# A change to a kernel

A Trainium2 kernel in raw Bass. Each change is traced through the code before it is run; then its result is given, and at the end why.

## The inputs

The reference program's inputs, by name, type and shape:

~~~text
x: float32 [8, 256, 320]
ctx_768: float32 [8, 77, 192]
L0_xattn_Wq: float32 [320, 320]
L0_xattn_Wk: float32 [192, 320]
L0_xattn_Wv: float32 [192, 320]
L0_xattn_Wq_ca: float32 [4, 320]
L0_xattn_Wk_ca: float32 [192, 320]
L0_xattn_Wv_ca: float32 [192, 320]
L0_xattn_Wout: float32 [320, 320]
L0_xattn_b_out: float32 [320]
L1_xattn_Wq: float32 [320, 320]
L1_xattn_Wk: float32 [192, 320]
L1_xattn_Wv: float32 [192, 320]
L1_xattn_Wo: float32 [320, 320]
L1_xattn_bo: float32 [320]
~~~

## The kernel

This version passes the check below. Parts that the changes do not touch are left out, as marked.

~~~python
import concourse.bass as bass
from concourse import mybir
from contextlib import ExitStack
import numpy as np
B, SQ, H = 8, 256, 320
CTX, CAD, T = 77, 192, 4
QT = SQ // 128
CK = CAD // 2
XG = [112, 112, 96]
HEADS0, D0, KEYS0 = 8, 40, CTX - T
HG0 = [3, 3, 2]
G0 = [h * D0 for h in HG0]
HEADS1, D1, KEYS1 = 20, 16, CTX
HG1 = [7, 7, 6]
TILES0 = [2, 2, 2]
TILES1 = [5, 5, 4]
T0, T1 = sum(TILES0), sum(TILES1)
V0C, V1C = 3 * D0 + 3, 7 * D1 + 7
CCOL = HEADS0 * CAD
NC = CCOL // 128
PAIRS = HEADS0 // 2
HT = HEADS0 * T
SCALE0, SCALE1 = float(D0) ** -0.5, float(D1) ** -0.5
JOBS_A, JOBS_B = 32, 24
USES_A, USES_B = JOBS_A // 4, JOBS_B // 4
A_Q01, A_Q2G, A_CS, A_SM, A_M, A_ST, A_CT, A_CU, A_U, A_S2, A_TR, A_EX, A_O = (
    0, 1, 2, 8, 11, 12, 15, 21, 23, 26, 27, 28, 29)
B_Q, B_SM, B_M, B_ST, B_O, B_U = 0, 2, 10, 12, 19, 21
def pieces(heads, keys):
    out = []
    for h in range(heads):
        k = 0
        while k < keys:
            tile, row = divmod(h * keys + k, 128)
            n = min(keys - k, 128 - row)
            out.append((h, k, n, tile, row))
            k += n
    return out
def offsets(sizes):
    return [sum(sizes[:i]) for i in range(len(sizes))]
TO0, TO1, HO0, HO1, GO0, XO = (offsets(s) for s in (TILES0, TILES1, HG0, HG1, G0, XG))
VT = [(o, min(128, B * CTX - o)) for o in range(0, B * CTX, 128)]
def v_pieces(keys):
    out = []
    for tile, (o, n) in enumerate(VT):
        for b in range(B):
            lo, hi = max(o, b * CTX), min(o + n, b * CTX + keys)
            if lo < hi:
                out.append((tile, lo - o, hi - lo, b, lo - b * CTX))
    return out
def v_loads(hg, keys, tiles):
    full = [n * keys // 128 for n in hg]
    rest = [n * keys % 128 for n in hg]
    out = [(128, g, 1, 0, full[g]) for g in range(3) if full[g] > 1] or [(128, 0, 3, 0, 1)]
    return out + [(rest[0], 0, 2, full[0], 1), (rest[2], 2, 1, full[2], 1)]
LOADS0, LOADS1 = v_loads(HG0, KEYS0, TILES0), v_loads(HG1, KEYS1, TILES1)
N_V0, N_V1 = 16 * len(LOADS0), 16 * len(LOADS1)
SMALL = {"ident": 128, "head0": 3, "head1": 7, "head8": 3 * HEADS0, "head96": HEADS0, "vhead0": T0 * 3, "vhead1": T1 * 7}
WIDE = {"wq1": H, "b0": 1, "b1": 1}
SPLIT = {"wq0": H, "wca": 3 * HT, "wo1": H}
def constants():
    c = {}
    c["ident"] = np.eye(128)
    head0 = np.zeros((128, 3))
    head1 = np.zeros((128, 7))
    head8 = np.zeros((128, 3, HEADS0))
    for r in range(120):
        head0[r, r // D0] = 1
    for r in range(112):
        head1[r, r // D1] = 1
    for g in range(3):
        for r in range(G0[g]):
            head8[r, g, HO0[g] + r // D0] = 1
    head96 = np.zeros((128, HEADS0))
    for i in range(3 * HT):
        head96[i, i % HT // T] = 1
    c["head0"], c["head1"], c["head8"], c["head96"] = head0, head1, head8.reshape(128, -1), head96
    for name, hg, to, ho, keys, tiles, cols, d in (("0", HG0, TO0, HO0, KEYS0, T0, V0C, D0), ("1", HG1, TO1, HO1, KEYS1, T1, V1C, D1)):
        sel = np.zeros((HEADS0 if name == "0" else hg[0], tiles, 128))
        v = np.zeros((128, tiles, cols))
        for g in range(3):
            for h, _, n, tile, row in pieces(hg[g], keys):
                sel[h + (ho[g] if name == "0" else 0), to[g] + tile, row:row + n] = 1
                v[row:row + n, to[g] + tile, hg[g] * d + h] = 1
        c["sel" + name], c["vone" + name] = sel.reshape(len(sel), -1), v.reshape(128, -1)
        mask = np.zeros((128, tiles, hg[0]))
        for g in range(3):
            for h, _, n, tile, row in pieces(hg[g], keys):
                mask[row:row + n, to[g] + tile, h] = 1
        c["vhead" + name] = mask.reshape(128, -1)
    expand = np.zeros((96, 2, SQ))
    for q, ch in enumerate(np.linspace(0, CAD - 1, SQ).astype(np.int64)):
        expand[ch % 96, ch // 96, q] = 1
    c["expand"] = expand.reshape(96, -1)
    spread = np.zeros((128, 2, 112))
    for i, heads in enumerate((HG1[0], HG1[2])):
        for r in range(heads * D1):
            spread[heads * D1 + r // D1, i, r] = 1
    c["spread1"] = spread.reshape(128, -1)
    c["small"] = np.concatenate([c.pop(n) for n in SMALL], axis=1)
    return {k: np.ascontiguousarray(v, dtype=np.float32) for k, v in c.items()}
def xattn_kernel(nc, t):
    f32, f32r = mybir.dt.float32, mybir.dt.float32r
    ALU, ACT, AX = mybir.AluOpType, mybir.ActivationFunctionType, mybir.AxisListType.X
    es = ExitStack()
    with es:
        def sb(name, shape, dt=f32):
            return es.enter_context(nc.sbuf_tensor(name, shape, dt))
        def sem(name):
            return es.enter_context(nc.semaphore(name))
        small = sb("small", [128, sum(SMALL.values())])
        o = offsets(list(SMALL.values()))
        ident, head0, head1, head8, head96, vhead0, vhead1 = (small[:, a:a + n] for a, n in zip(o, SMALL.values()))
        head8 = head8.rearrange("p (g h) -> p g h", g=3)
        vhead0, vhead1 = vhead0.rearrange("p (a h) -> p a h", h=3), vhead1.rearrange("p (a h) -> p a h", h=7)
        expand = sb("expand", [96, 2, SQ])
        spread1 = sb("spread1", [128, 2, 112])
        wide = sb("wide", [112, 3, sum(WIDE.values())])
        o = offsets(list(WIDE.values()))
        wq1, bias0, bias1 = (wide[:, :, a:a + n] for a, n in zip(o, WIDE.values()))
        whi = sb("whi", [112, 3, sum(SPLIT.values())], f32r)
        wlo = sb("wlo", [112, 3, sum(SPLIT.values())], f32r)
        o = offsets(list(SPLIT.values()))
        wq0, wca, wo1 = ([w[:, :, a:a + n] for w in (whi, wlo)] for a, n in zip(o, SPLIT.values()))
        bias0, bias1 = (w.rearrange("p g o -> p (g o)") for w in (bias0, bias1))
        wo0 = sb("wo0", [128, 3, H])
        enc = sb("enc", [CK, 2, B, CTX])
        kt0hi = sb("kt0hi", [120, 3, B, KEYS0], f32r)
        kt0lo = sb("kt0lo", [120, 3, B, KEYS0])
        kt1hi = sb("kt1hi", [112, 3, B, KEYS1], f32r)
        kt1lo = sb("kt1lo", [112, 3, B, KEYS1])
        k2t = sb("k2t", [120, 3, B * T])
        v2t = sb("v2t", [120, 3, B * T])
        ca = sb("ca", [3 * HT, B, CAD], f32r)
        xt = sb("xt", [112, 3, SQ])
        xthi = sb("xthi", [112, 3, SQ], f32r)
        xtlo = sb("xtlo", [112, 3, SQ], f32r)
        xres = sb("xres", [112, 3, SQ])
        xkeys = sb("xkeys", [128, QT, HEADS0, 64])
        cast = sb("cast", [97, CCOL], f32r)
        gst = sb("gst", [97, SQ], f32r)
        q0hi = sb("q0hi", [120 + HEADS0, 3, SQ], f32r)
        q0lo = sb("q0lo", [120, 3, SQ], f32r)
        q1hi = sb("q1hi", [119, 3, SQ], f32r)
        q1lo = sb("q1lo", [112, 3, SQ], f32r)
# ... lines 146 to 173 left out
        hsc = sb("hsc", [128, PAIRS, CAD])
        wk2b = sb("wk2b", [128, PAIRS, HT])
        s2t = sb("s2t", [HT, CAD])
        mx2 = sb("mx2", [96, 2 * HEADS0])
        sh2 = sb("sh2", [96, 2 * HEADS0, T])
# ... lines 179 to 184 left out
        def inside(buf, at=0):
            flat = buf if len(buf.shape) == 2 else buf[:, :, :].rearrange("p a n -> p (a n)")
            return flat[0:CK, at:at + 2 * H].rearrange("p (j n) -> p j n", j=2)
        p1flat = p1[:, :, :].rearrange("p a q -> p (a q)")
        kt1flat = kt1lo[:, :, :, :].rearrange("p g b k -> p (g b k)")
        wk0, wv0, wkca, wvca = inside(kt1flat), inside(kt1flat, 2 * H), inside(x1), inside(x1res)
        split_cols = 3 * sum(SPLIT.values())
        w_whole = p1flat[0:112, 0:split_cols]
        wk1, wv1 = inside(p1flat, split_cols), inside(p1flat, split_cols + 2 * H)
        wq0t = v1[0:120, :, :].rearrange("p a c -> p (a c)")[:, 0:3 * PAIRS * 128].rearrange("p (g n) -> p g n", g=3)
        k2bd, v2bd = rb, u1
        ca_whole = p0[0:3 * HT, :, :].rearrange("p a q -> p (a q)")
        vstage = pc[:, :, :].rearrange("p a n -> p (a n)")[:, 0:5 * H].rearrange("p (a n) -> p a n", a=5)
        wk2 = p1[:, 0:4, :]
        v2w = p1flat[:, 4 * SQ:4 * SQ + 2 * H].rearrange("p (a n) -> p a n", a=2)
        bank = [es.enter_context(nc.psum_tensor(f"bank{i}", [128, 512], f32)) for i in range(8)]
        def dram(name, shape, dt=f32):
            return nc.dram_tensor(name, shape, dt, kind="Internal").ap()
        sel_d = [dram("sel0_scratch", (HEADS0, T0 * 128)), dram("sel1_scratch", (7, T1 * 128))]
        v0_d = dram("v0_scratch", (B, HEADS0, KEYS0, D0))
        v1_d = dram("v1_scratch", (B, HEADS1, KEYS1, D1))
        wk2_d = dram("wk2_scratch", (B, 128, PAIRS, HT))
        v2w_d = dram("v2w_scratch", (B, HT, H))
        mtc_d = dram("mtc_scratch", (NC, 128))
        den0_d, r0_d = (dram(n, (HG0[0], 3, SQ)) for n in ("den0_scratch", "rec0_scratch"))
# ... lines 210 to 215 left out
        kv0_in, kv1_in, kvca_in, wq0t_in = (sem(n) for n in ("kv0_weights_loaded", "kv1_weights_loaded", "kvca_weights_loaded", "wq0t_loaded"))
        wsplit_in, ca_in, small_in, wide_in, wo0_in, expand_in, vones_in = (
            sem(n) for n in ("split_weights_loaded", "ca_loaded", "small_loaded", "wide_loaded", "wo0_loaded", "expand_loaded", "value_ones_loaded"))
        sel_copied = sem("sel_copied")
        sel_ready = sem("sel_loaded")
        ones_stored = sem("missing_heads_ones_stored")
        setup_full = sem("setup_bank_full")
        setup_copied, setup_k_split, k_hi_step = sem("setup_bank_copied"), sem("setup_k_split"), sem("setup_k_hi")
        init_dve = sem("dve_buffers_initialised")
        init_pool = sem("pool_buffers_initialised")
        ca_split, whi_ready, wlo_ready = sem("ca_split"), sem("weights_high_ready"), sem("weights_low_ready")
        xthi_ready, xtlo_ready = sem("xthi_ready"), sem("xtlo_ready")
        at1_whole, at1hi_ready = sem("at1_whole"), sem("at1hi_ready")
        v0_stored, v1_stored = sem("v0_stored"), sem("v1_stored")
        kv2_masked = sem("k2_v2_masked")
        dve_init_step = sem("dve_init_step")
        v2w_stored, wk2_stored = sem("v2w_stored"), sem("wk2_stored")
        xt_in, xres_in, xkeys_in, v2w_in, v0c_in, v1c_in = (
            sem(n) for n in ("xt_loaded", "xres_loaded", "xkeys_loaded", "v2w_loaded", "v0c_loaded", "v1c_loaded"))
        q0hi_ready, q0hi2_ready, q1hi_ready = sem("q0hi_ready"), sem("q0hi2_ready"), sem("q1hi_ready")
        mt0_placed, mt1_placed = sem("mt0_placed"), sem("mt1_placed")
        g_hi = sem("g_hi_written")
        k0_ready, k1_ready = (sem(n) for n in ("k0_ready", "k1_ready"))
        spread1_in = sem("spread1_loaded")
        tail_full = sem("tail_row_sums_spread")
        v0_ready, v1_ready, cast_ready = sem("v0_ready"), sem("v1_ready"), sem("cast_ready")
        mtc_ready, mtc_st, mtc_placed = sem("mtc_ready"), sem("mtc_stored"), sem("mtc_placed")
        den0_st, den1_st, denc_st = sem("den0_stored"), sem("den1_stored"), sem("denc_stored")
        den0_in, den1_in, denc_in = (sem(n) for n in ("den0_gathered", "den1_gathered", "denc_gathered"))
        rec0_ready, rec1_ready, recc_ready = (sem(n) for n in ("rec0_ready", "rec1_ready", "recc_ready"))
        rec0_st, rec1_st, recc_st = (sem(n) for n in ("rec0_stored", "rec1_stored", "recc_stored"))
        rb0_in, rb1_in, rbc_in = (sem(n) for n in ("rb0_spread", "rb1_spread", "rbc_spread"))
        at0_ready, at1_ready, hsc_ready = (sem(n) for n in ("at0_ready", "at1_ready", "hsc_ready"))
        wk2b_in, p2_ready = sem("wk2b_loaded"), sem("p2_ready")
        e2_ready, soft2 = sem("e2_ready"), sem("soft2_step")
        x1res_ready, out_stored = sem("x1res_ready"), sem("out_stored")
        def at(b, n, k):
            return b * n + k
        def wait(eng, s, b, n, k):
            v = at(b, n, k)
            if not isinstance(v, int) or v > 0:
                eng.wait_ge(s, v)
        def a_free(pe, b, j):
            wait(pe, free_a[j % 4], b, USES_A, j // 4)
        def a_full(eng, b, j):
            wait(eng, full_a[j % 4], b, USES_A, j // 4 + 1)
        def a_full_before(eng, b, j):
            wait(eng, full_a[j % 4], b, USES_A, j // 4 + 1 - USES_A)
        def a_drained(eng, b, *jobs):
            for j in jobs:
                wait(eng, free_a[j % 4], b, USES_A, j // 4 + 1)
        def uses_b(b, j):
            if isinstance(b, int) and b == B:
                return b * USES_B - 1
            none_yet = isinstance(b, int) and b == 0 and j < B_O
            return b * USES_B + (j // 4 - (1 if j % 4 in (B_O % 4, (B_O + 1) % 4) and not none_yet else 0))
        def b_drained(eng, b, *jobs):
            for j in jobs:
                eng.wait_ge(free_b[j % 4], uses_b(b, j) + 1)
        def b_free(pe, b, j):
            if not isinstance(b, int) or uses_b(b, j) > 0:
                pe.wait_ge(free_b[j % 4], uses_b(b, j))
        def b_full(eng, b, j):
            eng.wait_ge(full_b[j % 4], uses_b(b, j) + 1)
        def bank_a(j):
            return bank[j % 4]
        def bank_b(j):
            return bank[4 + j % 4]
        S_K0, S_V0, S_CA, S_K1, S_WK2, S_V2W, S_V1 = offsets([6, 5, 2, 6, 2, 2, 5])
        SETUP = S_V1 + 5
        HALVES = [(g, half) for g in range(3) for half in range(2)]
        def setup_bank(job):
            return bank[4 + job % 4]
        def setup_drained(eng, job):
            if S_K0 <= job < S_K0 + 6:
                eng.wait_ge(setup_k_split, job - S_K0 + 1)
            elif S_K1 <= job < S_K1 + 6:
                eng.wait_ge(setup_k_split, 6 + job - S_K1 + 1)
            else:
                eng.wait_ge(setup_copied, job + 1 - 6 * (1 if job < S_K1 else 2))
        TILE_GROUP0 = [(g, tile) for g in range(3) for tile in range(TILES0[g])]
        TILE_GROUP1 = [(g, tile) for g in range(3) for tile in range(TILES1[g])]
        def schedule(eng, body):
            body(0, True, False, False, True)
            body(1, True, True, False, True)
            with eng.Fori(2, B - 1) as b:
                body(b, True, True, True, True)
            body(B - 1, True, True, True, False)
            body(B, False, True, True, False)
            body(B + 1, False, False, True, False)
        block = es.enter_context(nc.Block())
        @block.sync
        def _(sp):
            def load_xt(b):
                sp.dma_start(xt[:, :, :], t["xt"][b]).then_inc(xt_in, 16)
            def load_xres(b):
                sp.dma_start(xres[:, :, :], t["xt"][b]).then_inc(xres_in, 16)
            def load_xkeys(b):
                sp.dma_start(xkeys[:, :, :, 0:D0].rearrange("p k h d -> p (k h) d"), t["x"][b].rearrange("p (a d) -> p a d", d=D0))\
                    .then_inc(xkeys_in, 16)
            def load_v2w(b):
                sp.dma_start(wo0[96:128, 2, :], v2w_d[b, :, :]).then_inc(v2w_in, 16)
            def load_wk2(b):
                sp.dma_start(wk2b[:, :, :], wk2_d[b, :, :, :]).then_inc(wk2b_in, 16)
            def spread(src, heads, d, done):
                sp.dma_start(rb[0:heads * d, :, :], src.rearrange("h g q -> h (g q)").unsqueeze(1).to_broadcast([heads, d, 3 * SQ]))\
                    .then_inc(done, 16)
# ... lines 323 to 339 left out
            for w, name, done in ((wk0, "wk0", kv0_in), (wv0, "wv0", kv0_in)):
                sp.dma_start(w, t[name].rearrange("(j p) n -> p j n", p=CK)).then_inc(done, 16)
            sp.dma_start(w_whole, t["wsplit"]).then_inc(wsplit_in, 16)
            load_xt(0)
            sp.dma_start(ca_whole, t["ca"]).then_inc(ca_in, 16)
# ... lines 345 to 364 left out
            def store_v(stage, dst, keys, first_job, done):
                for tile, row, n, b, k in v_pieces(keys):
                    setup_drained(sp, first_job + tile)
                    sp.dma_start(dst[b, :, k:k + n, :].rearrange("h k d -> k h d"),
                                 stage[row:row + n, tile, :].rearrange("k (h d) -> k h d", d=dst.shape[3])).then_inc(done, 16)
                sp.wait_ge(done, 16 * len(v_pieces(keys)))
# ... lines 371 to 373 left out
            def body(b, do_a, do_b, do_c, more_a):
# ... lines 375 to 402 left out
                if do_a:
# ... lines 404 to 409 left out
                    sp.dma_start(den0_d[:, 0:2, :], u0[120:123, 0:2, :]).then_inc(den0_st, 16)
                    sp.dma_start(den0_d[0:HG0[2], 2, :], u0[G0[2]:G0[2] + HG0[2], 2, :]).then_inc(den0_st, 16)
                    wait(sp, recc_ready, b, 1, 1)
                    sp.dma_start(rc_d.rearrange("o p c -> (o p c)").rearrange("(r n) -> r n", r=128), recc[:, :]).then_inc(recc_st, 16)
# ... lines 414 to 460 left out
        def _(pe):
            mm, tr = nc.tensor.matmul, nc.tensor.transpose
            def setup_free_bank(job):
                if job >= 4:
                    setup_drained(pe, job - 4)
                return setup_bank(job)
            def setup_k(w, keys, rows, offs, job):
                for g, half in HALVES:
                    ps = setup_free_bank(job)
                    for j in range(2):
                        last = mm(ps[0:rows[g], 0:4 * keys], w[:, j, offs[g]:offs[g] + rows[g]],
                                  enc[:, j, 4 * half:4 * half + 4, 0:keys], start=j == 0, stop=j == 1)
                    last.then_inc(setup_full, 1)
                    job += 1
            def setup_v(w, job):
                flat = enc[:, :, :, :].rearrange("p j b k -> p j (b k)")
                for o, n in VT:
                    ps = setup_free_bank(job)
                    for j in range(2):
                        last = mm(ps[0:n, 0:H], flat[:, j, o:o + n], w[:, j, :], start=j == 0, stop=j == 1)
                    last.then_inc(setup_full, 1)
                    job += 1
            def setup_ca(job, w):
                pe.wait_ge(kvca_in, 32)
                ps = setup_free_bank(job)
                for g in range(3):
                    for j in range(2):
                        last = mm(ps[0:G0[g], g * B * T:(g + 1) * B * T], w[:, j, GO0[g]:GO0[g] + G0[g]],
                                  enc[:, j, :, KEYS0:CTX], start=j == 0, stop=j == 1)
                last.then_inc(setup_full, 1)
            def setup_ca_products():
# ... lines 492 to 502 left out
                for half in range(2):
                    ps = setup_free_bank(S_V2W + half)
                    for g in range(3):
                        last = mm(ps[:, 0:H], v2bd[0:G0[g], g, 128 * half:128 * (half + 1)], wo0[0:G0[g], g, :],
                                  start=g == 0, stop=g == 2)
                    last.then_inc(setup_full, 1)
            pe.wait_ge(kv0_in, 48)
            setup_k(wk0, KEYS0, G0, GO0, S_K0)
            setup_v(wv0, S_V0)
            pe.wait_ge(whi_ready, 1)
            pe.wait_ge(wlo_ready, 1)
            def body(b, do_a, do_b, do_c, more_a):
                last_step = not do_a and not do_b
                def q1_projection(i):
# ... lines 517 to 528 left out
                    last.then_inc(full_b[(B_Q + i) % 4], 1)
                def products(out, w, cols, hi, lo):
                    last = None
                    for k in range(3):
                        r = XG[k]
                        for n, (wpart, part) in enumerate(((w[0], hi), (w[0], lo), (w[1], hi))):
                            last = mm(out, wpart[0:r, k, cols], part[0:r, k, :], start=k == n == 0, stop=k == n == 2)
                    return last
                def spread_row_sums(g):
                    if g == 0:
                        pe.wait_ge(spread1_in, 16)
                        a_drained(pe, B - 1, A_O, A_O + 1, A_O + 2)
                    b_drained(pe, b - 2, B_U + g)
                    rows = HG1[g] * (D1 + 1)
                    mm(bank[g + 1][0:XG[g], 0:SQ], spread1[0:rows, g // 2, 0:XG[g]], u1[0:rows, g, :], start=True, stop=True)\
                        .then_inc(tail_full, 1)
                def output_projection(i):
                    if i == 0:
                        wait(pe, at1_ready, b - 2, 2, 2)
                    b_free(pe, b - 1, B_O + i)
                    for e, m in enumerate(((0, 1), (2,))[i]):
                        last = products(bank_b(B_O + i)[0:XG[m], e * SQ:(e + 1) * SQ], wo1, slice(XO[m], XO[m] + XG[m]), at1hi, at1lo)
                    last.then_inc(full_b[(B_O + i) % 4], 1)
                def layer1_values(b1, g):
                    b_drained(pe, b1, *range(B_ST + TO1[g] // 2, B_ST + (TO1[g] + TILES1[g] + 1) // 2))
                    b_free(pe, b1, B_U + g)
                    rows = HG1[g] * (D1 + 1)
                    for tile in range(TILES1[g]):
                        last = mm(bank_b(B_U + g)[0:rows, 0:SQ], v1[:, TO1[g] + tile, 0:rows], p1[:, TO1[g] + tile, :],
                                  start=tile == 0, stop=tile == TILES1[g] - 1)
                    last.then_inc(full_b[(B_U + g) % 4], 1)
                def layer1_maxima(q, first, last_):
                    if q == first == 0:
                        wait(pe, q1hi_ready, b - 1, 2, 2)
                        wait(pe, k1_ready, b - 1, 1, 1)
                    for i in range(first, last_):
                        job, parts = B_SM + 4 * q + i, SM1_PARTS[i]
                        b_free(pe, b - 1, job)
                        for g, k, cols, c in parts:
                            last = mm(bank_b(job)[:, c:c + cols], q1hi[0:XG[g], g, q * 128:(q + 1) * 128],
                                      k1hi[0:XG[g], 128 * TO1[g] + k:128 * TO1[g] + k + cols], start=True, stop=True)
                        last.then_inc(full_b[job % 4], 1)
                def ca_maxima(first, last_):
                    if first == 0:
                        wait(pe, cast_ready, b, 1, 1)
                        a_drained(pe, b, A_Q2G)
                    for i in range(first, last_):
                        a_free(pe, b, A_CS + i)
                        for e in range(2):
                            c = (2 * i + e) * 128
                            last = mm(bank_a(A_CS + i)[:, e * SQ:(e + 1) * SQ], cast[0:96, c:c + 128], gst[0:96, :], start=True, stop=True)
                        last.then_inc(full_a[(A_CS + i) % 4], 1)
                if do_a:
                    wait(pe, xthi_ready, b, 1, 1)
                    wait(pe, xtlo_ready, b, 1, 1)
                    a_free(pe, b, A_Q01)
                    for g in range(2):
                        last = products(bank_a(A_Q01)[0:G0[g], g * SQ:(g + 1) * SQ], wq0, slice(GO0[g], GO0[g] + G0[g]), xthi, xtlo)
                    last.then_inc(full_a[A_Q01 % 4], 1)
                    a_free(pe, b, A_Q2G)
                    products(bank_a(A_Q2G)[0:G0[2], 0:SQ], wq0, slice(GO0[2], H), xthi, xtlo)
                    products(bank_a(A_Q2G)[0:3 * HT, SQ:2 * SQ], wca, slice(0, 3 * HT), xthi, xtlo)\
                        .then_inc(full_a[A_Q2G % 4], 1)
                if isinstance(b, int) and b == 0:
                    setup_ca(S_CA, wkca)
                if do_b:
                    q1_projection(0)
                if do_a:
                    ca_maxima(0, 4)
                if do_b:
                    q1_projection(1)
                if do_a:
                    ca_maxima(4, NC // 2)
                    wait(pe, q0hi_ready, b, 1, 1)
                    wait(pe, q0hi2_ready, b, 1, 1)
                    if isinstance(b, int) and b == 0:
                        pe.wait_ge(init_pool, 1)
                        pe.wait_ge(init_dve, 1)
                        pe.wait_ge(small_in, 16)
                    wait(pe, k0_ready, b, 1, 1)
                    for i in range(3):
                        a_free(pe, b, A_SM + i)
                        for q, g in (((i, 0), (i, 1)) if i < 2 else ((0, 2), (1, 2))):
# ... lines 612 to 634 left out
                def layer0_scores(i):
                    if i == 0:
                        a_drained(pe, b, A_Q01, A_Q2G)
                        wait(pe, mt0_placed, b, 16, 16)
                        if isinstance(b, int) and b == 0:
                            pe.wait_ge(sel_ready, 32)
                    a_free(pe, b, A_ST + i)
                    for e in range(2):
                        tile = 2 * i + e
                        g = TILE_GROUP0[tile][0]
                        ps = bank_a(A_ST + i)[:, e * SQ:(e + 1) * SQ]
                        keys = slice(tile * 128, (tile + 1) * 128)
                        mm(ps, k0hi[:, keys], q0hi[:, g, :], start=True, stop=False)
                        mm(ps, k0hi[0:120, keys], q0lo[:, g, :], start=False, stop=False)
                        last = mm(ps, k0lo[:, keys], q0hi[0:120, g, :], start=False, stop=True)
                    last.then_inc(full_a[(A_ST + i) % 4], 1)
                if do_b:
# ... lines 652 to 728 left out
                if do_a:
# ... lines 730 to 732 left out
                    for p in range(PAIRS):
                        last = mm(bank_a(A_S2)[0:HT, 0:CAD], wk2b[:, p, :], hsc[:, p, :], start=p == 0, stop=p == PAIRS - 1)
                    last.then_inc(full_a[A_S2 % 4], 1)
                    a_drained(pe, b, A_S2)
                    a_free(pe, b, A_TR)
                    for c in range(2):
                        last = mm(bank_a(A_TR)[0:96, c * HT:(c + 1) * HT], s2t[:, c * 96:(c + 1) * 96], ident[0:HT, 0:HT], start=True, stop=True)
                    last.then_inc(full_a[A_TR % 4], 1)
                if do_a:
                    wait(pe, at0_ready, b, 2, 2)
                    wait(pe, v2w_in, b, 16, 16)
                    def layer0_output(m):
                        a_free(pe, b, A_O + m)
                        for g in range(2):
                            mm(bank_a(A_O + m)[0:XG[m], 0:SQ], wo0[0:120, g, XO[m]:XO[m] + XG[m]], at0[0:120, g, :], start=g == 0, stop=False)
# ... lines 748 to 764 left out
        def _(act):
            def copy(out, in_):
                return nc.scalar.activation(out, in_, ACT.Copy)
            def setup_copy(job, *pairs):
                act.wait_ge(setup_full, job + 1)
                for dst, src in pairs:
                    last = copy(dst, src)
                last.then_inc(setup_copied, 1)
            def setup_v(stage, job):
                for tile, (_, n) in enumerate(VT):
                    setup_copy(job + tile, (stage[0:n, tile, :], setup_bank(job + tile)[0:n, 0:H]))
            act.wait_ge(wsplit_in, 16)
            copy(whi[:, :, :].rearrange("p g n -> p (g n)"), w_whole).then_inc(whi_ready, 1)
            def split_x(b):
                wait(act, xt_in, b, 16, 16)
                copy(xthi[:, :, :], xt[:, :, :]).then_inc(xthi_ready, 1)
            def copy_u1(b1, *groups):
                wait(act, at1_ready, b1, 2, 0)
                for g in groups:
                    b_full(act, b1, B_U + g)
                    rows = HG1[g] * (D1 + 1)
                    copy(u1[0:rows, g, :], bank_b(B_U + g)[0:rows, 0:SQ]).then_inc(free_b[(B_U + g) % 4], 1)
            split_x(0)
            setup_v(vstage, S_V0)
            def body(b, do_a, do_b, do_c, more_a):
                last_step = not do_a and not do_b
                if do_a:
                    a_full(act, b, A_Q01)
                    copy(q0hi[0:120, 0:2, :], bank_a(A_Q01)[0:120, :].rearrange("p (g q) -> p g q", q=SQ)).then_inc(q0hi_ready, 1)
                if isinstance(b, int) and b == 0:
                    for job, kt in ((S_CA, k2t), (S_CA + 1, v2t)):
                        setup_copy(job, *((kt[0:G0[g], g, :], setup_bank(job)[0:G0[g], g * B * T:(g + 1) * B * T]) for g in range(3)))
                    act.wait_ge(v0_stored, 16 * len(v_pieces(KEYS0)))
                if isinstance(b, int) and b == 1:
                    act.wait_ge(wk2_stored, 16 * PAIRS)
                    act.wait_ge(v2w_stored, 16)
                    act.wait_ge(v1_stored, 16 * len(v_pieces(KEYS1)))
                if do_b:
                    for i in range(2):
                        b_full(act, b - 1, B_Q + i)
                        dst, src = ((q1hi[0:112, 0:2, :], bank_b(B_Q)[0:112, :].rearrange("p (g q) -> p g q", q=SQ)),
                                    (q1hi[0:96, 2, :], bank_b(B_Q + 1)[0:96, 0:SQ]))[i]
                        copy(dst, src).then_inc(q1hi_ready, 1)
                if do_c:
                    copy_u1(b - 2, 1, 2)
                if do_a:
                    for i in range(3):
                        a_full(act, b, A_ST + i)
                        nc.scalar.activation(p0[:, 2 * i:2 * i + 2, :].rearrange("p a q -> p (a q)"), bank_a(A_ST + i)[:, :], ACT.Exp, scale=SCALE0)\
                            .then_inc(free_a[(A_ST + i) % 4], 1)
                    for c in range(3):
                        for k in range(QT):
                            job = A_CT + 2 * c + k
                            a_full(act, b, job)
                            nc.scalar.activation(pc[:, k, c * 512:(c + 1) * 512], bank_a(job)[:, :], ACT.Exp, scale=SCALE0)\
                                .then_inc(free_a[job % 4], 1)
                if do_a:
                    wait(act, hsc_ready, b, 1, 0)
                    for i in range(2):
                        a_full(act, b, A_CU + i)
                        copy(uc[:, 2 * i:2 * i + 2, :].rearrange("p e c -> p (e c)"), bank_a(A_CU + i)[:, 0:2 * CAD])\
                            .then_inc(free_a[(A_CU + i) % 4], 1)
                    wait(act, at0_ready, b, 2, 0)
                    for g in range(3):
                        a_full(act, b, A_U + g)
                        rows = G0[g] + HG0[g]
                        copy(u0[0:rows, g, :], bank_a(A_U + g)[0:rows, 0:SQ]).then_inc(free_a[(A_U + g) % 4], 1)
                if do_a and more_a:
                    a_full(act, b, A_U + 2)
                    split_x(b + 1)
                if do_c:
                    wait(act, at1_whole, b - 2, 2, 2)
                    copy(at1hi[:, 0:2, :], u1[0:112, 0:2, :])
                    copy(at1hi[0:96, 2, :], u1[0:96, 2, :]).then_inc(at1hi_ready, 1)
                if isinstance(b, int) and b == 0:
                    act.wait_ge(wlo_ready, 1)
                    for half in range(2):
                        setup_copy(S_WK2 + half, (wk2[:, 2 * half:2 * half + 2, :].rearrange("p a n -> p (a n)"), setup_bank(S_WK2 + half)[:, :]))
# ... lines 843 to 845 left out
                if do_b:
                    for i in range(T1 // 2):
                        b_full(act, b - 1, B_ST + i)
                        nc.scalar.activation(p1[:, 2 * i:2 * i + 2, :].rearrange("p a q -> p (a q)"), bank_b(B_ST + i)[:, :], ACT.Exp, scale=SCALE1)\
                            .then_inc(free_b[(B_ST + i) % 4], 1)
                if do_b:
                    copy_u1(b - 1, 0)
                if do_a:
                    a_full(act, b, A_S2)
                    copy(s2t[:, :], bank_a(A_S2)[0:HT, 0:CAD]).then_inc(free_a[A_S2 % 4], 1)
                    a_drained(act, b, A_TR)
                    nc.scalar.activation(e2[:, :, :], sh2[:, :, :], ACT.Exp, scale=SCALE0).then_inc(e2_ready, 1)
            schedule(act, body)
        @block.vector
        def _(dve):
            tt, cp = nc.vector.tensor_tensor, nc.vector.tensor_copy
            nc.vector.memset(xkeys[:, :, :, :].rearrange("p k h d -> p (k h d)"), 0.0).then_inc(dve_init_step, 1)
            nc.vector.memset(q0lo[:, 2, :].bitcast(f32), 0.0)
# ... lines 864 to 868 left out
            nc.vector.memset(rbc[:, :, :].rearrange("p a c -> p (a c)"), 1.0)
            nc.vector.memset(gst[96:97, :].bitcast(f32), 1.0)
            nc.vector.memset(v0c[:, :, :], 0.0)
            nc.vector.memset(v1c[:, :, :], 0.0)
            dve.wait_ge(dve_init_step, 1)
            nc.vector.memset(xkeys[:, :, :, D0:D0 + 1].rearrange("p k h d -> p (k h) d"), 1.0).then_inc(init_dve, 1)
            def split_k(hi, lo, keys, rows, first, done):
                for i, (g, half) in enumerate(HALVES):
                    dve.wait_ge(setup_full, first + i + 1)
                    part = hi[0:rows[g], g, 4 * half:4 * half + 4, :].rearrange("p b k -> p (b k)")
                    rest = lo[0:rows[g], g, 4 * half:4 * half + 4, :].rearrange("p b k -> p (b k)")
                    ps = setup_bank(first + i)[0:rows[g], 0:4 * keys]
                    cp(part, ps).then_inc(k_hi_step, 1)
                    dve.wait_ge(k_hi_step, done + i + 1)
                    tt(rest, ps, part.bitcast(f32), ALU.subtract).then_inc(setup_k_split, 1)
            split_k(kt0hi, kt0lo, KEYS0, G0, S_K0, 0)
            dve.wait_ge(whi_ready, 1)
            tt(wlo[:, :, :].rearrange("p g n -> p (g n)"), w_whole, whi[:, :, :].rearrange("p g n -> p (g n)").bitcast(f32), ALU.subtract)\
                .then_inc(wlo_ready, 1)
            dve.wait_ge(ca_in, 16)
            flat = ca[:, :, :].rearrange("p b c -> p (b c)")
            cp(flat, ca_whole).then_inc(ca_split, 1)
            dve.wait_ge(ca_split, 1)
            tt(flat[64:96, :], ca_whole[64:96, :], flat[64:96, :].bitcast(f32), ALU.subtract).then_inc(ca_split, 1)
            dve.wait_ge(small_in, 16)
            dve.wait_ge(wide_in, 16)
            def mask_kv2():
                setup_drained(dve, S_CA + 1)
                for src, dst in ((k2t, k2bd), (v2t, v2bd)):
                    for g in range(3):
                        r = G0[g]
                        tt(dst[0:r, g, :].rearrange("p (b h t) -> p b h t", b=B, h=HEADS0),
                           src[0:r, g, :].rearrange("p (b t) -> p b t", t=T).unsqueeze(2).to_broadcast([r, B, HEADS0, T]),
                           head8[0:r, g, :].unsqueeze(1).unsqueeze(3).to_broadcast([r, B, HEADS0, T]), ALU.mult).then_inc(kv2_masked, 1)
            def body(b, do_a, do_b, do_c, more_a):
                last_step = not do_a and not do_b
                def ca_maxima(first, last_):
                    for i in range(first, last_):
                        a_full(dve, b, A_CS + i)
                        nc.vector.tensor_reduce(out=negmc[:, 2 * i:2 * i + 2], in_=bank_a(A_CS + i)[:, :].rearrange("p (e k) -> p e k", e=2),
                                                axis=AX, op=ALU.max, negate=True).then_inc(free_a[(A_CS + i) % 4], 1)
                def layer1_maxima(q):
                    for i in range(4):
                        job = B_SM + 4 * q + i
                        b_full(dve, b - 1, job)
                        ps = bank_b(job)
                        if i == 1:
                            dst = negm1[:, q, 0:14].rearrange("p (g h) -> p g h", g=2)[:, :, 4:7]
                            src = ps[:, 0:464].rearrange("p (g k) -> p g k", g=2)[:, :, 0:231].rearrange("p g (h k) -> p g h k", k=KEYS1)
                        else:
                            h, n = ((0, 4), None, (7, 4), (14, 6))[i]
                            dst = negm1[:, q, h:h + n]
                            src = ps[:, 0:n * KEYS1].rearrange("p (h k) -> p h k", k=KEYS1)
                        nc.vector.tensor_reduce(out=dst, in_=src, axis=AX, op=ALU.max, negate=True)\
                            .then_inc(free_b[job % 4], 1)
                if do_a:
                    a_full(dve, b, A_Q2G)
                    ps = bank_a(A_Q2G)
                    cp(q0hi[0:G0[2], 2, :], ps[0:G0[2], 0:SQ]).then_inc(q0hi2_ready, 1)
                    cp(gst[0:96, :], ps[0:96, SQ:2 * SQ]).then_inc(g_hi, 1)
                    wait(dve, q0hi2_ready, b, 1, 1)
                    tt(q0lo[0:G0[2], 2, :], ps[0:G0[2], 0:SQ], q0hi[0:G0[2], 2, :].bitcast(f32), ALU.subtract)
                    wait(dve, g_hi, b, 1, 1)
                    tt(gst[32:64, :], ps[32:64, SQ:2 * SQ], gst[32:64, :].bitcast(f32), ALU.subtract)\
                        .then_inc(free_a[A_Q2G % 4], 1)
                    wait(dve, q0hi_ready, b, 1, 1)
                    tt(q0lo[:, 0:2, :], bank_a(A_Q01)[0:120, :].rearrange("p (g q) -> p g q", q=SQ), q0hi[0:120, 0:2, :].bitcast(f32),
                       ALU.subtract).then_inc(free_a[A_Q01 % 4], 1)
                if do_a:
                    ca_maxima(0, 3)
                if do_a:
                    ca_maxima(3, NC // 2)
                if do_a:
                    for i in range(3):
                        a_full(dve, b, A_SM + i)
                        if i < 2:
                            dst = negm0[:, i, 0:6].rearrange("p (g h) -> p g h", g=2)
                            src = bank_a(A_SM + i)[:, 0:440].rearrange("p (g k) -> p g k", g=2)[:, :, 0:219]\
                                .rearrange("p g (h k) -> p g h k", k=KEYS0)
                        else:
                            dst = negm0[:, :, 6:8]
                            src = bank_a(A_SM + i)[:, 0:292].rearrange("p (q h k) -> p q h k", q=2, k=KEYS0)
                        nc.vector.tensor_reduce(out=dst, in_=src, axis=AX, op=ALU.max, negate=True)\
                            .then_inc(free_a[(A_SM + i) % 4], 1)
                if do_b:
                    for i, (r, gs) in enumerate(((112, slice(0, 2)), (96, slice(2, 3)))):
                        wait(dve, q1hi_ready, b - 1, 2, i + 1)
                        n = (gs.stop - gs.start) * SQ
                        tt(q1lo[0:r, gs, :], bank_b(B_Q + i)[0:r, 0:n].rearrange("p (g q) -> p g q", q=SQ),
                           q1hi[0:r, gs, :].bitcast(f32), ALU.subtract).then_inc(free_b[(B_Q + i) % 4], 1)
                if do_a:
                    a_full(dve, b, A_M)
                    cp(mtc[:, :], bank_a(A_M)[0:NC, SQ:SQ + 128]).then_inc(mtc_ready, 1)
                    cp(mt0[0:HEADS0, :], bank_a(A_M)[0:HEADS0, 0:SQ]).then_inc(free_a[A_M % 4], 1)
                if isinstance(b, int) and b == 0:
                    mask_kv2()
# ... lines 965 to 971 left out
                if do_b:
                    for q in range(QT):
                        b_full(dve, b - 1, B_M + q)
                        cp(mt1[:, :, q * 128:(q + 1) * 128], bank_b(B_M + q)[0:7, 0:384].rearrange("p (g q) -> p g q", g=3))\
                            .then_inc(free_b[(B_M + q) % 4], 1)
                if do_c:
                    if not last_step:
                        wait(dve, rb1_in, b - 2, 16, 16)
                        tt(u1[0:112, 0:2, :], u1[0:112, 0:2, :], rb[0:112, 0:2, :], ALU.mult).then_inc(at1_whole, 1)
                        tt(u1[0:96, 2, :], u1[0:96, 2, :], rb[0:96, 2, :], ALU.mult).then_inc(at1_whole, 1)
                    else:
                        for g in range(3):
                            dve.wait_ge(tail_full, g + 1)
                            nc.vector.reciprocal(rb[0:XG[g], g, :], bank[g + 1][0:XG[g], 0:SQ]).then_inc(rec1_ready, 1)
                            dve.wait_ge(rec1_ready, B - 1 + g + 1)
                            last = tt(u1[0:XG[g], g, :], u1[0:XG[g], g, :], rb[0:XG[g], g, :], ALU.mult)
                            if g > 0:
                                last.then_inc(at1_whole, 1)
                if do_c:
                    wait(dve, at1hi_ready, b - 2, 1, 1)
                    tt(at1lo[:, 0:2, :], u1[0:112, 0:2, :], at1hi[:, 0:2, :].bitcast(f32), ALU.subtract).then_inc(at1_ready, 1)
                    tt(at1lo[0:96, 2, :], u1[0:96, 2, :], at1hi[0:96, 2, :].bitcast(f32), ALU.subtract).then_inc(at1_ready, 1)
                if do_a:
                    wait(dve, denc_in, b, 16, 16)
                    nc.vector.reciprocal(recc[:, :], denc[:, :]).then_inc(recc_ready, 1)
                if do_a:
                    wait(dve, den0_in, b, 16, 16)
                    nc.vector.reciprocal(rec0[:, :], den0[:, :]).then_inc(rec0_ready, 1)
                    wait(dve, rbc_in, b, 32, 32)
                    tt(hsc[:, :, :], uc[:, :, :], rbc[:, :, :], ALU.mult).then_inc(hsc_ready, 1)
                if do_c:
                    wait(dve, x1res_ready, b - 2, 1, 1)
# ... lines 1004 to 1009 left out
                if do_a:
                    wait(dve, rb0_in, b, 16, 16)
                    tt(at0[0:120, 0:2, :], u0[0:120, 0:2, :], rb[:, 0:2, :], ALU.mult).then_inc(at0_ready, 1)
                    tt(at0[0:80, 2, :], u0[0:80, 2, :], rb[0:80, 2, :], ALU.mult).then_inc(at0_ready, 1)
                    a_full(dve, b, A_TR)
                    s2 = bank_a(A_TR)[0:96, 0:2 * HT].rearrange("p (h t) -> p h t", t=T)
# ... lines 1016 to 1023 left out
                    wait(dve, soft2, b, 3, 3)
                    tt(p2[:, :, :], e2[:, :, :], rc2[:, :].unsqueeze(2).to_broadcast([96, 2 * HEADS0, T]), ALU.mult).then_inc(p2_ready, 1)
                    a_full(dve, b, A_EX)
                    cp(at0[96:128, 2, :], bank_a(A_EX)[96:128, 0:SQ]).then_inc(free_a[A_EX % 4], 1)
                if do_a:
                    wait(dve, xres_in, b, 16, 16)
# ... lines 1030 to 1038 left out
        def _(pool):
# ... lines 1040 to 1044 left out
            def build_cast(b):
                nc.gpsimd.tensor_tensor(cast[0:96, :].rearrange("p (h c) -> p h c", c=CAD),
                                        (ca[:, b, :] if isinstance(b, int) else ca[:, bass.ds(b, 1), :].rearrange("p o c -> p (o c)"))
                                        .bitcast(f32).unsqueeze(1).to_broadcast([96, HEADS0, CAD]),
                                        head96[0:96, :].unsqueeze(2).to_broadcast([96, HEADS0, CAD]), ALU.mult).then_inc(cast_ready, 1)
            def build_v(layer, b):
                vc, mask, v, hg, to, tiles, d, ready, loaded, count = (
                    (v0c, vhead0, v0, HG0, TO0, TILES0, D0, v0_ready, v0c_in, N_V0),
                    (v1c, vhead1, v1, HG1, TO1, TILES1, D1, v1_ready, v1c_in, N_V1))[layer]
                wait(pool, loaded, b, count, count)
                for g in range(3):
                    a, n, h = to[g], tiles[g], hg[g]
                    last = nc.gpsimd.tensor_tensor(
                        v[:, a:a + n, 0:h * d].rearrange("p a (h d) -> p a h d", d=d),
                        vc[:, a:a + n, :].unsqueeze(2).to_broadcast([128, n, h, d]),
                        mask[:, a:a + n, 0:h].unsqueeze(3).to_broadcast([128, n, h, d]), ALU.mult)
                last.then_inc(ready, 1)
            def build_k(layer, b):
                hi, lo, mask, khi, klo, hg, rows, to, keys, ready = (
                    (kt0hi, kt0lo, head0, k0hi, k0lo, HG0, G0, TO0, KEYS0, k0_ready),
                    (kt1hi, kt1lo, head1, k1hi, k1lo, HG1, XG, TO1, KEYS1, k1_ready))[layer]
                for kt, dst in ((hi, khi), (lo, klo)):
                    for g in range(3):
                        r, h, o = rows[g], hg[g], 128 * to[g]
                        last = nc.gpsimd.tensor_tensor(
                            dst[0:r, o:o + h * keys].rearrange("p (h k) -> p h k", k=keys),
                            kt[0:r, g, b, :].bitcast(f32).unsqueeze(1).to_broadcast([r, h, keys]),
                            mask[0:r, 0:h].unsqueeze(2).to_broadcast([r, h, keys]), ALU.mult)
                last.then_inc(ready, 1)
            def split_x(b):
                wait(pool, xthi_ready, b, 1, 1)
                nc.gpsimd.tensor_tensor(xtlo[:, :, :], xt[:, :, :], xthi[:, :, :].bitcast(f32), ALU.subtract).then_inc(xtlo_ready, 1)
            split_x(0)
            pool.wait_ge(ca_split, 2)
# ... lines 1079 to 1083 left out
            def body(b, do_a, do_b, do_c, more_a):
# ... lines 1085 to 1095 left out
                if do_a and more_a:
                    a_full(pool, b, A_CT + 5)
                    build_cast(b + 1)
                    a_full(pool, b, A_ST + 2)
                    build_k(0, b + 1)
                    a_full(pool, b, A_U + 2)
                    build_v(0, b + 1)
                    split_x(b + 1)
# ... lines 1104 to 1111 left out
                                                       bias1[0:r, g:g + 1].to_broadcast([r, SQ]), ALU.add)
                    last.then_inc(x1res_ready, 1)
            schedule(pool, body)
_OUT = (B, 112, 3, SQ)
def kernel(**inputs):
    import concourse.bacc as bacc
    from concourse.bass_utils import run_bass_kernel_spmd
    a = {k: np.asarray(v) for k, v in inputs.items()}
    x, ctx = a["x"], a["ctx_768"]
    wca = np.zeros((H, HEADS0, T), np.float32)
    wq0t = np.zeros((H, PAIRS, 2, 64), np.float32)
    for h in range(HEADS0):
        wca[h * D0:(h + 1) * D0, h, :] = a["L0_xattn_Wq_ca"].T[h * D0:(h + 1) * D0]
    wq0t[:, :, :, 0:D0] = a["L0_xattn_Wq"].T.reshape(H, PAIRS, 2, D0)
    wca = wca.reshape(H, HT)
    def groups(w, sizes, rows):
        out = np.zeros((rows, 3, w.shape[1]), np.float32)
        for g, o in enumerate(offsets(sizes)):
            out[0:sizes[g], g] = w[o:o + sizes[g]]
        return out
    wide = np.concatenate([a["L1_xattn_Wq"], a["L0_xattn_b_out"].reshape(H, 1), a["L1_xattn_bo"].reshape(H, 1)], axis=1)
    wsplit = np.concatenate([a["L0_xattn_Wq"], wca, wca, wca, a["L1_xattn_Wo"]], axis=1)
    xt = np.zeros((B, 3 * 112, SQ), np.float32)
    xt[:, 0:H] = x.transpose(0, 2, 1)
    arrays = {
        "xt": xt.reshape(B, 3, 112, SQ).transpose(0, 2, 1, 3), "x": x.reshape(B, QT, 128, H).transpose(0, 2, 1, 3).reshape(B, 128, QT * H),
        "enc": ctx.transpose(2, 0, 1).reshape(CAD, B * CTX),
        "ca": np.broadcast_to(ctx[:, KEYS0:, :].transpose(1, 0, 2), (3, HEADS0, T, B, CAD)).reshape(3 * HT, B * CAD),
        "wk0": a["L0_xattn_Wk"], "wv0": a["L0_xattn_Wv"], "wkca": a["L0_xattn_Wk_ca"], "wvca": a["L0_xattn_Wv_ca"],
        "wk1": a["L1_xattn_Wk"], "wv1": a["L1_xattn_Wv"],
        "wide": groups(wide, XG, 112), "wsplit": groups(wsplit, XG, 112).reshape(112, -1), "wo0": groups(a["L0_xattn_Wout"], G0, 128), "wq0t": groups(wq0t.reshape(H, PAIRS * 128), G0, 120),
        **constants(),
    }
    nc = bacc.Bacc("TRN2", target_bir_lowering=False, num_devices=1)
    f32 = mybir.dt.float32
    feed, t = {}, {}
    for name, v in arrays.items():
        feed["in_" + name] = np.ascontiguousarray(v)
        t[name] = nc.dram_tensor("in_" + name, v.shape, f32, kind="ExternalInput").ap()
    t["out"] = nc.dram_tensor("out_t", _OUT, f32, kind="ExternalOutput").ap()
    xattn_kernel(nc, t)
    r = run_bass_kernel_spmd(nc, [feed], core_ids=[0])
    out = np.asarray(r.results[0]["out_t"]).transpose(0, 3, 2, 1).reshape(B, SQ, 3 * 112)
    return np.ascontiguousarray(out[:, :, 0:H])
~~~

## The check

Each version is built for the chip and then run in the instruction-level simulator with its race detector on. The run must end, and the outputs must be finite and agree with the reference within bounds. A version can fail by a data race, a semaphore race, a deadlock, NaN or inf, wrong values, a read of memory that it has not written, or a refusal by the build. The simulator fills memory that was never written with NaN and refuses most reads of bytes that still belong to an earlier tile.

## Change 1, to the kernel above

~~~diff
--- before.py
+++ after.py
@@ -57,7 +57,8 @@
 N_V0, N_V1 = 16 * len(LOADS0), 16 * len(LOADS1)
 SMALL = {"ident": 128, "head0": 3, "head1": 7, "head8": 3 * HEADS0, "head96": HEADS0, "vhead0": T0 * 3, "vhead1": T1 * 7}
 WIDE = {"wq1": H, "b0": 1, "b1": 1}
-SPLIT = {"wq0": H, "wca": 3 * HT, "wo1": H}
+CA_ROW = 96
+SPLIT = {"wq0": H + CA_ROW - G0[2] + HT, "wo1": H}
 def constants():
     c = {}
     c["ident"] = np.eye(128)
@@ -121,7 +122,7 @@
         whi = sb("whi", [112, 3, sum(SPLIT.values())], f32r)
         wlo = sb("wlo", [112, 3, sum(SPLIT.values())], f32r)
         o = offsets(list(SPLIT.values()))
-        wq0, wca, wo1 = ([w[:, :, a:a + n] for w in (whi, wlo)] for a, n in zip(o, SPLIT.values()))
+        wq0, wo1 = ([w[:, :, a:a + n] for w in (whi, wlo)] for a, n in zip(o, SPLIT.values()))
         bias0, bias1 = (w.rearrange("p g o -> p (g o)") for w in (bias0, bias1))
         wo0 = sb("wo0", [128, 3, H])
         enc = sb("enc", [CK, 2, B, CTX])
@@ -234,7 +235,7 @@
             sem(n) for n in ("xt_loaded", "xres_loaded", "xkeys_loaded", "v2w_loaded", "v0c_loaded", "v1c_loaded"))
         q0hi_ready, q0hi2_ready, q1hi_ready = sem("q0hi_ready"), sem("q0hi2_ready"), sem("q1hi_ready")
         mt0_placed, mt1_placed = sem("mt0_placed"), sem("mt1_placed")
-        g_hi = sem("g_hi_written")
+        g_hi, g_copied = sem("g_hi_written"), sem("g_hi_copied")
         k0_ready, k1_ready = (sem(n) for n in ("k0_ready", "k1_ready"))
         spread1_in = sem("spread1_loaded")
         tail_full = sem("tail_row_sums_spread")
@@ -572,6 +573,7 @@
                     if first == 0:
                         wait(pe, cast_ready, b, 1, 1)
                         a_drained(pe, b, A_Q2G)
+                        wait(pe, g_copied, b, 1, 1)
                     for i in range(first, last_):
                         a_free(pe, b, A_CS + i)
                         for e in range(2):
@@ -586,8 +588,7 @@
                         last = products(bank_a(A_Q01)[0:G0[g], g * SQ:(g + 1) * SQ], wq0, slice(GO0[g], GO0[g] + G0[g]), xthi, xtlo)
                     last.then_inc(full_a[A_Q01 % 4], 1)
                     a_free(pe, b, A_Q2G)
-                    products(bank_a(A_Q2G)[0:G0[2], 0:SQ], wq0, slice(GO0[2], H), xthi, xtlo)
-                    products(bank_a(A_Q2G)[0:3 * HT, SQ:2 * SQ], wca, slice(0, 3 * HT), xthi, xtlo)\
+                    products(bank_a(A_Q2G)[:, 0:SQ], wq0, slice(GO0[2], GO0[2] + 128), xthi, xtlo)\
                         .then_inc(full_a[A_Q2G % 4], 1)
                 if isinstance(b, int) and b == 0:
                     setup_ca(S_CA, wkca)
@@ -791,6 +792,8 @@
                 if do_a:
                     a_full(act, b, A_Q01)
                     copy(q0hi[0:120, 0:2, :], bank_a(A_Q01)[0:120, :].rearrange("p (g q) -> p g q", q=SQ)).then_inc(q0hi_ready, 1)
+                    a_full(act, b, A_Q2G)
+                    copy(gst[2 * HT:3 * HT, :], bank_a(A_Q2G)[CA_ROW:CA_ROW + HT, 0:SQ]).then_inc(g_copied, 1)
                 if isinstance(b, int) and b == 0:
                     for job, kt in ((S_CA, k2t), (S_CA + 1, v2t)):
                         setup_copy(job, *((kt[0:G0[g], g, :], setup_bank(job)[0:G0[g], g * B * T:(g + 1) * B * T]) for g in range(3)))
@@ -925,11 +928,11 @@
                     a_full(dve, b, A_Q2G)
                     ps = bank_a(A_Q2G)
                     cp(q0hi[0:G0[2], 2, :], ps[0:G0[2], 0:SQ]).then_inc(q0hi2_ready, 1)
-                    cp(gst[0:96, :], ps[0:96, SQ:2 * SQ]).then_inc(g_hi, 1)
+                    cp(gst[0:HT, :], ps[CA_ROW:CA_ROW + HT, 0:SQ]).then_inc(g_hi, 1)
                     wait(dve, q0hi2_ready, b, 1, 1)
                     tt(q0lo[0:G0[2], 2, :], ps[0:G0[2], 0:SQ], q0hi[0:G0[2], 2, :].bitcast(f32), ALU.subtract)
                     wait(dve, g_hi, b, 1, 1)
-                    tt(gst[32:64, :], ps[32:64, SQ:2 * SQ], gst[32:64, :].bitcast(f32), ALU.subtract)\
+                    tt(gst[HT:2 * HT, :], ps[CA_ROW:CA_ROW + HT, 0:SQ], gst[0:HT, :].bitcast(f32), ALU.subtract)\
                         .then_inc(free_a[A_Q2G % 4], 1)
                     wait(dve, q0hi_ready, b, 1, 1)
                     tt(q0lo[:, 0:2, :], bank_a(A_Q01)[0:120, :].rearrange("p (g q) -> p g q", q=SQ), q0hi[0:120, 0:2, :].bitcast(f32),
@@ -1130,7 +1133,7 @@
             out[0:sizes[g], g] = w[o:o + sizes[g]]
         return out
     wide = np.concatenate([a["L1_xattn_Wq"], a["L0_xattn_b_out"].reshape(H, 1), a["L1_xattn_bo"].reshape(H, 1)], axis=1)
-    wsplit = np.concatenate([a["L0_xattn_Wq"], wca, wca, wca, a["L1_xattn_Wo"]], axis=1)
+    wsplit = np.concatenate([a["L0_xattn_Wq"], np.zeros((H, CA_ROW - G0[2]), np.float32), wca, a["L1_xattn_Wo"]], axis=1)
     xt = np.zeros((B, 3 * 112, SQ), np.float32)
     xt[:, 0:H] = x.transpose(0, 2, 1)
     arrays = {
~~~

### Trace

1. Hunks in order.
 - Constants: `CA_ROW = 96`; `SPLIT` becomes `wq0` of H + CA_ROW - G0[2] + HT columns plus `wo1`.
 - SBUF views: `wca` disappears from the split of `whi`/`wlo`.
 - Semaphores: `g_copied` is added.
 - PE `ca_maxima`: gains `wait(pe, g_copied, b, 1, 1)`.
 - PE projection: two `products` into `bank_a(A_Q2G)` become one, 128 rows by 256 columns.
 - ACT: new wait on `A_Q2G`, and a copy of PSUM rows 96:128 into `gst[64:96]`.
 - DVE: `gst[0:32]` and `gst[32:64]` now come from PSUM rows 96:128.
 - Host: `wsplit` is repacked with 16 zero columns and one `wca`.

2. Shapes. D0 = 40 and HG0 = [3, 3, 2] give G0 = [120, 120, 80] and GO0 = [0, 120, 240]. HT = 32. The new `wq0` width is 320 + 96 - 80 + 32 = 368, and with `wo1` the total is 688. The host concatenates 320 + 16 + 32 + 320 = 688 columns, and `groups(wsplit, XG, 112).reshape(112, -1)` gives 112 by 2064, equal to `w_whole` with `split_cols` = 2064. `wo1` begins at 368 on both sides.

3. Does the projection select the right columns? `slice(GO0[2], GO0[2] + 128)` is 240:368. Columns 240:320 are the last Q group, 320:336 are zeros and 336:368 are `wca`. Output rows are therefore 0:80 for q, 80:96 zero and 96:128 for the CA product. The loop takes k = 0, 1, 2 with 112, 112, 96 rows and three hi/lo products each: nine matmuls, `start` only on the first. The output has 256 fp32 columns, half a bank. Every PSUM row is written, so this closes.

4. Do the moved scratch views collide? `p1flat` has 14 * 256 = 3584 columns. `wk1` is at 2064:2704 and `wv1` at 2704:3344. `wk2` uses 0:1024 and `v2w` 1024:1664, below `wk1` as before. ACT writes `wk2` after `act.wait_ge(wlo_ready, 1)`, so the split has already consumed that part of `w_whole`. The rest of the `v2w` path is partly left out. The smaller allocation raises no space question.

5. Does the arithmetic in `gst` still agree with `cast`? DVE leaves rows 0:32 and 32:64 of `ca` rounded, and 64:96 as the remainder. The products needed are hi*hi, hi*lo and lo*hi, so `gst` must be hi, remainder, hi. New rows 0:32 are the rounded copy, rows 32:64 are `ps[96:128] - gst[0:32]`, and rows 64:96 are ACT's f32r copy of the same PSUM rows. Row 96 keeps its memset value. Values close.

6. Are the operands legal? ACT reads 32 partitions starting at 96 and writes 32 starting at 64; DVE reads at 96 and writes at 0 or 32. All starts are quadrant starts. The subtraction has one PSUM input at quadrant 3 and one SBUF input at quadrant 0. The Trainium skill's VectorE page places the start-partition refusal on the SBUF inputs, and here there is only one SBUF input. Only one tensor input is PSUM, which is also allowed. This closes.

7. Does DVE read its own write safely? `cp(gst[0:HT, :], ...)` increments `g_hi`; before the subtraction stands `wait(dve, g_hi, b, 1, 1)`, which waits for b + 1. At b = 0, 3 and 7 that is 1, 4 and 8. The wait covers the read of rows 0:32, and the subtraction writes the disjoint rows 32:64.

8. Does PE see ACT's rows, and can PE overwrite the bank early? `free_a[1]` is incremented by DVE's subtraction alone and does not cover ACT. The next job on bank 1 after job 1 is job 5, which is `A_CS + 3`. PE reaches it after `ca_maxima(0, 4)` has begun, where the `first == 0` branch holds `wait(pe, g_copied, b, 1, 1)`. That wait also covers the read of `gst[64:96]`. Jobs 2 to 4 follow the same wait. The PE side closes.

9. Can ACT overwrite `gst` while an earlier batch reads it? ACT waits `a_full(act, b, A_Q2G)`: `full_a[1]` at least 8b + 1, thus 1, 25 and 57 at b = 0, 3 and 7. PE issues those projections after the previous batch's CA matmuls, and matmuls complete in program order by the skill's TensorE page. This closes.

10. Can the added ACT wait make a cycle? At b = 0, PE issues `A_Q01` and `A_Q2G` before `setup_ca`, while ACT waits for both before its S_CA copies. `xthi` and `setup_v` are done before ACT's body. For later b, bank 1 must be drained of the prior job 29; its drain is left out. DVE already had to pass `A_Q2G` before producing the rest of its batch. No cycle appears in the printed lines.

11. What orders ACT's and DVE's accesses of bank 1 against each other? ACT waits `full_a[1]`, then reads `bank_a(A_Q2G)[96:128, 0:256]`. DVE waits on the same value, copies `ps[0:80, 0:256]`, then reads `ps[96:128, 0:256]` twice. The increment `g_copied` is waited on only by PE. DVE's next wait on ACT, `wait(dve, q0hi_ready, b, 1, 1)`, comes after both reads and is signalled by the copy before ACT's new one. Nothing in ACT waits on `g_hi`.

12. Is a pair of reads harmless? The PSUM page says that two engines on one bank and one 32-partition quadrant collide, ScalarE read with VectorE read included, and that colliding reads return wrong data. Here both are bank 1, quadrant 3, in every batch with `do_a`. The first DVE copy touches quadrants 0 to 2 only, but the second copy and the subtraction share quadrant 3 with ACT.

13. Could timing separate them? ACT first copies `A_Q01`, 512 columns, then waits for job 1. DVE first does the 80-row copy. Both become ready on one increment, so ACT's 256-column read can overlap DVE's second read, and no semaphore excludes it. In the printed code, the other banks read by both engines are ordered: `A_Q01` by `q0hi_ready`, and `B_Q` by `q1hi_ready`.

14. Weighing. Packing, values, legality, PE reuse and the `gst` lifetime all hold. The one fault is the unordered access of quadrant 3 of bank 1 by ACT and DVE, a PSUM bank conflict that begins in batch 0. It involves reads only, so a detector that compares only writes with other accesses would let it through; that is the main doubt. The forecast is a bank conflict reported as a race.

Verdict before the run: it fails with a data race (chance of passing: 42 in 100).

### Result

The version failed with a data race.

~~~text
PsumBankConflict: PSUM bank conflict (core 0): Activation READ(bank1) and the earlier DVE READ(bank1) both use PSUM bank 1, partitions 96-127, and nothing orders them: the earlier instruction is DVE instruction #29 and engine Activation is only synchronized with DVE instructions through #25.
Prior Instruction I-2414 : DVE TensorCopy out=[dt.float32r@gst_set:[[256, 32], [1, 256]]] in=[dt.float32@bank1_set+49152:[[512, 32], [1, 256]]]  update:S[g_hi_written]++1
Current Instruction I-2008 : ACT Activation wait:S[bank_a1_full]>=1 out=[dt.float32r@gst_set+16384:[[256, 32], [1, 256]]] in=[dt.float32@bank1_set+49152:[[512, 32], [1, 256]], 0, 1, 0] func=ActivationFunctionType.Copy  update:S[g_hi_copied]++1
~~~

## Trying a fix

Step 11 found this: the message's Activation I-2008 and DVE I-2414 (#29) both read bank 1, partitions 96-127, while ACT is synchronized with DVE only through #25. DVE must wait on `g_copied` before its bank reads, which also covers the unreported subtraction; making ACT wait on `g_hi` would not.

~~~diff
--- before.py
+++ after.py
@@ -927,4 +927,5 @@
                 if do_a:
                     a_full(dve, b, A_Q2G)
+                    wait(dve, g_copied, b, 1, 1)
                     ps = bank_a(A_Q2G)
                     cp(q0hi[0:G0[2], 2, :], ps[0:G0[2], 0:SQ]).then_inc(q0hi2_ready, 1)
~~~

ACT increments `g_copied` once per batch, so DVE's wait for b + 1 puts all its reads of bank 1 after ACT's copy, and `free_a[1]` then covers ACT too. ACT's copy needs only PE's two projections, so the wait should close no cycle; later increments come from the same in-order engine. The main risk is a fault hidden in batch 0, in the repacked weights or left-out lines, but the printed values and offsets agree. Chance of passing: 88 in 100.

The patched version passed the check.

The run confirms that the wait on `g_copied` orders these reads and closes no cycle; the patched version was not run on a chip. It orders more than needed: the first DVE copy reads rows 0:80, outside quadrant 3, so its overlap with ACT's copy is given up. "ACT's copy needs only PE's two projections" is false: ACT's earlier in-order work, with its waits, comes first. PE's own wait on `g_copied` is now redundant.

## Why change 1 failed

The deciding rule is in the Trainium skill's PSUM page: accesses by two engines to one bank and one 32-partition quadrant must be ordered, reads included. Before the change only DVE read the `A_Q2G` job; ACT read bank 1 only for other jobs, such as `A_ST + 1`.

A chip is harmed too where the reads overlap: that page measured ScalarE-read with VectorE-read raising `PSUM_COLLISION`, mostly with wrong data. Not run on a chip here.

The trace in hindsight. The forecast was right, for the right cause. Step 11 decided it by following the waits between the two engines, and step 12 supplied the rule. Recounted values agree: 688 and 2064 columns, `full_a[1]` thresholds 1, 25 and 57, job 5 as `A_CS + 3`. The doubt in step 14, that "a detector that compares only writes with other accesses would let it through", is settled: this checker reports read against read. Step 4 rests on the left-out declaration of `p1` for its 3584 columns, and step 10 on a left-out drain of job 29. The patched version keeps the packing, columns and `gst` layout of steps 2 to 5 and ACT's wait for `A_Q2G`, and it passed, so those risks are closed in the simulator.

To carry over. When a second engine starts to read a PSUM bank that another engine already reads on the same full semaphore, look for a wait between the two readers in each shared 32-partition quadrant, because two reads also conflict.
